# Attention stage: PSUM bank of the transposed maxima, place of the causal mask in the scores, and engine order with its waits

A Trainium2 kernel in raw Bass, reviewed for correctness before it was run.

## The reference

~~~python
import numpy as np
import jax
import jax.numpy as jnp
def _softmax(x, axis=-1):
    return jax.nn.softmax(x, axis=axis)
def _gelu(x):
    return jax.nn.gelu(x, approximate=True)
def _silu(x):
    return jax.nn.silu(x)
def _sigmoid(x):
    return jax.nn.sigmoid(x)
def _layernorm(x, axis=-1, eps=1e-05):
    m = jnp.mean(x, axis=axis, keepdims=True)
    v = jnp.var(x, axis=axis, keepdims=True)
    return (x - m) / jnp.sqrt(v + eps)
def _scatter_add(tgt, idx, src, axis=0):
    return tgt.at[idx].add(src)
def _segment_sum(src, seg, n):
    return jax.ops.segment_sum(src, seg, n)
kernel_name = 'mk_xattn_ffn_d2_seqx_r8_54e696'
def setup_inputs(seed: int=0):
    np.random.seed(seed)
    _w = jnp.asarray
    def _rec_inputs():
        import jax
        import jax.numpy as jnp
        _rk = jax.random.key(seed)
        x = -0.0002928 + 1 * jax.random.normal(jax.random.fold_in(_rk, 1), (32, 128, 128), jnp.float32)
        _lenS = 128 - jax.random.randint(jax.random.fold_in(_rk, 7), (32,), 0, max(1, 128 // 4) + 1, jnp.int32)
        _lenS2 = 128 - jax.random.randint(jax.random.fold_in(_rk, 8), (32,), 0, max(1, 128 // 4) + 1, jnp.int32)
        _ctx_1024P = jax.random.normal(jax.random.fold_in(_rk, 11), (32, 16, 128), jnp.float32)
        _ctx_1024c = jax.random.dirichlet(jax.random.fold_in(_rk, 511), 0.3 * jnp.ones((16,), jnp.float32), (32, 128))
        _ctx_1024t = jnp.einsum('bsk,bkd->bsd', _ctx_1024c, _ctx_1024P)
        _ctx_1024t = _ctx_1024t * jax.lax.rsqrt(jnp.mean(jnp.square(_ctx_1024t)) + 1e-12) * 0.953939
        ctx_1024 = -1.39393e-06 + 0.999914 * (_ctx_1024t + 0.3 * jax.random.normal(jax.random.fold_in(_rk, 611), (32, 128, 128), jnp.float32))
        return (x, ctx_1024)
    x, ctx_1024 = _rec_inputs()
    def _L0_xattn_setup():
        import jax, jax.numpy as jnp
        import numpy as np
        D_MODEL = 128
        N_HEAD = 16
        N_D = D_MODEL // N_HEAD
        key = jax.random.key(seed)
        ks = jax.random.split(key, 11)
        B, T, D = (2, 256, D_MODEL)
        s = 1.0 / np.sqrt(D)
        return {'q': jax.random.normal(ks[0], (B, T, D), jnp.float32), 'k': jax.random.normal(ks[1], (B, T, D), jnp.float32), 'v': jax.random.normal(ks[2], (B, T, D), jnp.float32), 'w_q': jax.random.normal(ks[3], (D, D), jnp.float32) * s, 'b_q': jax.random.normal(ks[4], (D,), jnp.float32) * 0.01, 'w_k': jax.random.normal(ks[5], (D, D), jnp.float32) * s, 'b_k': jax.random.normal(ks[6], (D,), jnp.float32) * 0.01, 'w_v': jax.random.normal(ks[7], (D, D), jnp.float32) * s, 'b_v': jax.random.normal(ks[8], (D,), jnp.float32) * 0.01, 'w_o': jax.random.normal(ks[9], (D, D), jnp.float32) * s, 'b_o': jax.random.normal(ks[10], (D,), jnp.float32) * 0.01}
    _L0_xattn_all = _L0_xattn_setup()
    _L0_xattn_in = {k: v for k, v in _L0_xattn_all.items() if k in ('w_q', 'b_q', 'w_k', 'b_k', 'w_v', 'b_v', 'w_o', 'b_o')}
    del _L0_xattn_all
    def _L0_ffn_setup():
        import jax, jax.numpy as jnp
        import numpy as np
        B, S, H, E = (2, 1024, 128, 8)
        SCALE = 0.5
        key = jax.random.key(seed)
        k1, k2 = jax.random.split(key)
        x = jax.random.normal(k1, (B, S, H), dtype=jnp.float32)
        gate_w = jax.random.normal(k2, (E, H), dtype=jnp.float32) * 0.02
        coeff = SCALE * (1.0 + 0.05 * jnp.arange(E, dtype=jnp.float32))
        expert_w = coeff[:, None, None] * jnp.eye(H, dtype=jnp.float32)
        return {'x': x, 'gate_w': gate_w, 'expert_w': expert_w}
    _L0_ffn_all = _L0_ffn_setup()
    _L0_ffn_in = {k: v for k, v in _L0_ffn_all.items() if k in ('gate_w', 'expert_w')}
    del _L0_ffn_all
    def _L1_xattn_setup():
        import jax, jax.numpy as jnp
        import numpy as np
        HIDDEN = 128
        HEADS = 16
        HEAD_DIM = HIDDEN // HEADS
        key = jax.random.key(seed)
        ks = jax.random.split(key, 11)
        B, T, D = (2, 256, HIDDEN)
        s = 1.0 / np.sqrt(D)
        return {'query': jax.random.normal(ks[0], (B, T, D), jnp.float32), 'key': jax.random.normal(ks[1], (B, T, D), jnp.float32), 'value': jax.random.normal(ks[2], (B, T, D), jnp.float32), 'Wq': jax.random.normal(ks[3], (D, D), jnp.float32) * s, 'bq': jnp.zeros((D,), jnp.float32), 'Wk': jax.random.normal(ks[4], (D, D), jnp.float32) * s, 'bk': jnp.zeros((D,), jnp.float32), 'Wv': jax.random.normal(ks[5], (D, D), jnp.float32) * s, 'bv': jnp.zeros((D,), jnp.float32), 'Wo': jax.random.normal(ks[6], (D, D), jnp.float32) * s, 'bo': jnp.zeros((D,), jnp.float32)}
    _L1_xattn_all = _L1_xattn_setup()
    _L1_xattn_in = {k: v for k, v in _L1_xattn_all.items() if k in ('Wq', 'bq', 'Wk', 'bk', 'Wv', 'bv', 'Wo', 'bo')}
    del _L1_xattn_all
    def _L1_ffn_setup():
        import jax, jax.numpy as jnp
        import numpy as np
        NUM_EXPERTS = 8
        TOP_K = 2
        B, T, D, F = (4, 256, 128, 352)
        key = jax.random.key(seed)
        ks = jax.random.split(key, 5)
        return {'x': jax.random.normal(ks[0], (B, T, D), dtype=jnp.float32), 'router_w': jax.random.normal(ks[1], (D, NUM_EXPERTS), dtype=jnp.float32) * 0.02, 'gate_proj': jax.random.normal(ks[2], (NUM_EXPERTS, D, F), dtype=jnp.float32) * 0.02, 'up_proj': jax.random.normal(ks[3], (NUM_EXPERTS, D, F), dtype=jnp.float32) * 0.02, 'down_proj': jax.random.normal(ks[4], (NUM_EXPERTS, F, D), dtype=jnp.float32) * 0.02}
    _L1_ffn_all = _L1_ffn_setup()
    _L1_ffn_in = {k: v for k, v in _L1_ffn_all.items() if k in ('router_w', 'gate_proj', 'up_proj', 'down_proj')}
    del _L1_ffn_all
    return {'x': x, 'ctx_1024': ctx_1024, 'L0_xattn_w_q': _L0_xattn_in['w_q'], 'L0_xattn_b_q': _L0_xattn_in['b_q'], 'L0_xattn_w_k': _L0_xattn_in['w_k'], 'L0_xattn_b_k': _L0_xattn_in['b_k'], 'L0_xattn_w_v': _L0_xattn_in['w_v'], 'L0_xattn_b_v': _L0_xattn_in['b_v'], 'L0_xattn_w_o': _L0_xattn_in['w_o'], 'L0_xattn_b_o': _L0_xattn_in['b_o'], 'L0_ffn_gate_w': _L0_ffn_in['gate_w'], 'L0_ffn_expert_w': _L0_ffn_in['expert_w'], 'L1_xattn_Wq': _L1_xattn_in['Wq'], 'L1_xattn_bq': _L1_xattn_in['bq'], 'L1_xattn_Wk': _L1_xattn_in['Wk'], 'L1_xattn_bk': _L1_xattn_in['bk'], 'L1_xattn_Wv': _L1_xattn_in['Wv'], 'L1_xattn_bv': _L1_xattn_in['bv'], 'L1_xattn_Wo': _L1_xattn_in['Wo'], 'L1_xattn_bo': _L1_xattn_in['bo'], 'L1_ffn_router_w': _L1_ffn_in['router_w'], 'L1_ffn_gate_proj': _L1_ffn_in['gate_proj'], 'L1_ffn_up_proj': _L1_ffn_in['up_proj'], 'L1_ffn_down_proj': _L1_ffn_in['down_proj']}
def reference(x, ctx_1024, L0_xattn_w_q, L0_xattn_b_q, L0_xattn_w_k, L0_xattn_b_k, L0_xattn_w_v, L0_xattn_b_v, L0_xattn_w_o, L0_xattn_b_o, L0_ffn_gate_w, L0_ffn_expert_w, L1_xattn_Wq, L1_xattn_bq, L1_xattn_Wk, L1_xattn_bk, L1_xattn_Wv, L1_xattn_bv, L1_xattn_Wo, L1_xattn_bo, L1_ffn_router_w, L1_ffn_gate_proj, L1_ffn_up_proj, L1_ffn_down_proj):
    import jax
    import jax.numpy as jnp
    def _L0_xattn_ref(q, k, v, w_q, b_q, w_k, b_k, w_v, b_v, w_o, b_o):
        import jax, jax.numpy as jnp
        import numpy as np
        D_MODEL = 128
        N_HEAD = 16
        N_D = D_MODEL // N_HEAD
        B, T, D = q.shape
        H, Dh = (N_HEAD, N_D)
        qp = q @ w_q.T + b_q
        kp = k @ w_k.T + b_k
        vp = v @ w_v.T + b_v
        qh = qp.reshape(B, T, H, Dh).transpose(0, 2, 1, 3)
        kh = kp.reshape(B, T, H, Dh).transpose(0, 2, 1, 3)
        vh = vp.reshape(B, T, H, Dh).transpose(0, 2, 1, 3)
        scale = 1.0 / jnp.sqrt(jnp.asarray(Dh, qh.dtype))
        score = jnp.einsum('bhqd,bhkd->bhqk', qh, kh) * scale
        attn = jax.nn.softmax(score, axis=-1)
        out = jnp.einsum('bhqk,bhkd->bhqd', attn, vh)
        out = out.transpose(0, 2, 1, 3).reshape(B, T, D)
        return out @ w_o.T + b_o
    def _L0_ffn_ref(x, gate_w, expert_w):
        import jax, jax.numpy as jnp
        import numpy as np
        B, S, H, E = (2, 1024, 128, 8)
        SCALE = 0.5
        scores = jnp.einsum('bsh,eh->bse', x, gate_w)
        chosen = jnp.argmax(scores, axis=-1)
        onehot = jax.nn.one_hot(chosen, gate_w.shape[0], dtype=x.dtype)
        expert_out = jnp.einsum('bsh,efh->bsef', x, expert_w)
        return x + jnp.einsum('bsef,bse->bsf', expert_out, onehot)
    def _L1_xattn_ref(query, key, value, Wq, bq, Wk, bk, Wv, bv, Wo, bo):
        import jax, jax.numpy as jnp
        import numpy as np
        HIDDEN = 128
        HEADS = 16
        HEAD_DIM = HIDDEN // HEADS
        B, Tq, D = query.shape
        Tk = key.shape[1]
        H, Hd = (HEADS, HEAD_DIM)
        Q = (query @ Wq + bq).reshape(B, Tq, H, Hd).transpose(0, 2, 1, 3)
        K = (key @ Wk + bk).reshape(B, Tk, H, Hd).transpose(0, 2, 1, 3)
        V = (value @ Wv + bv).reshape(B, Tk, H, Hd).transpose(0, 2, 1, 3)
        scale = jnp.sqrt(jnp.asarray(Hd, Q.dtype))
        scores = jnp.einsum('bhqd,bhkd->bhqk', Q, K) / scale
        causal = jnp.triu(jnp.ones((Tq, Tk), bool), k=1)
        scores = jnp.where(causal[None, None], jnp.asarray(-jnp.inf, scores.dtype), scores)
        attn = jax.nn.softmax(scores, axis=-1)
        out = jnp.einsum('bhqk,bhkd->bhqd', attn, V)
        out = out.transpose(0, 2, 1, 3).reshape(B, Tq, D)
        return out @ Wo + bo
    def _L1_ffn_ref(x, router_w, gate_proj, up_proj, down_proj):
        import jax, jax.numpy as jnp
        import numpy as np
        NUM_EXPERTS = 8
        TOP_K = 2
        B, T, D, F = (4, 256, 128, 352)
        scores = jnp.einsum('btd,de->bte', x, router_w).astype(jnp.float32)
        probs = jax.nn.softmax(scores, axis=-1)
        routing_weights, routing_idx = jax.lax.top_k(probs, TOP_K)
        routing_weights = (routing_weights / jnp.sum(routing_weights, axis=-1, keepdims=True)).astype(x.dtype)
        one_hot = jax.nn.one_hot(routing_idx, NUM_EXPERTS, dtype=x.dtype)
        expert_w = jnp.einsum('btke,btk->bte', one_hot, routing_weights)
        dispatched = jnp.einsum('btd,btke->bted', x, one_hot)
        gate = jnp.einsum('bted,edf->btef', dispatched, gate_proj)
        up = jnp.einsum('bted,edf->btef', dispatched, up_proj)
        acts = jax.nn.silu(gate) * up
        expert_out = jnp.einsum('btef,efd->bted', acts, down_proj)
        return jnp.einsum('bted,bte->btd', expert_out, expert_w)
    x = x + _L0_xattn_ref(_layernorm(x, axis=-1), ctx_1024, ctx_1024, L0_xattn_w_q, L0_xattn_b_q, L0_xattn_w_k, L0_xattn_b_k, L0_xattn_w_v, L0_xattn_b_v, L0_xattn_w_o, L0_xattn_b_o)
    x = x + _L0_ffn_ref(_layernorm(x, axis=-1), L0_ffn_gate_w, L0_ffn_expert_w)
    x = x + _L1_xattn_ref(_layernorm(x, axis=-1), ctx_1024, ctx_1024, L1_xattn_Wq, L1_xattn_bq, L1_xattn_Wk, L1_xattn_bk, L1_xattn_Wv, L1_xattn_bv, L1_xattn_Wo, L1_xattn_bo)
    x = x + _L1_ffn_ref(_layernorm(x, axis=-1), L1_ffn_router_w, L1_ffn_gate_proj, L1_ffn_up_proj, L1_ffn_down_proj)
    return x
_drawn_inputs = setup_inputs
def setup_inputs(seed=0):
    import zlib
    import numpy as np
    out = dict(_drawn_inputs(seed))
    spreads = {'L1_xattn_bq': (0.0, 0.8),
     'L1_xattn_bk': (0.0, 0.8),
     'L1_xattn_bv': (0.0, 0.1),
     'L1_xattn_bo': (0.0, 0.1)}
    factors = {'L0_xattn_b_q': 8.0,
     'L0_xattn_b_k': 8.0,
     'L0_xattn_b_v': 5.698,
     'L0_xattn_b_o': 5.574,
     'L0_ffn_gate_w': 2.702,
     'L1_ffn_router_w': 8.0,
     'L1_ffn_gate_proj': 8.0,
     'L1_ffn_up_proj': 8.0,
     'L1_ffn_down_proj': 8.0}
    for name, (base, spread) in spreads.items():
        noise = np.random.default_rng([zlib.crc32(name.encode()), seed]).standard_normal(out[name].shape)
        drawn = base * np.exp(spread * noise) if base else spread * noise
        out[name] = jnp.asarray(drawn.astype(out[name].dtype))
    for name, factor in factors.items():
        out[name] = (out[name] * factor).astype(out[name].dtype)
    return out
~~~

## The kernel before

This version passed the check below.

Parts that the change does not touch are left out, as marked.

~~~python
from contextlib import ExitStack
import concourse.bass as bass
from concourse import mybir
ALU = mybir.AluOpType
ACT = mybir.ActivationFunctionType
AX_X = mybir.AxisListType.X
F32 = mybir.dt.float32
BF16 = mybir.dt.bfloat16
FP16 = mybir.dt.float16
I32 = mybir.dt.int32
B = 32
T = 128
D = 128
H = 16
DH = D // H
G = 4
NG = B // G
GT = G * T
VW = DH + 1
H2 = H // 2
RUNS = ((0, 0, 3), (3, 0, 2), (5, 0, 1))
K_RUNS = ((0, 0, 3), (3, 1, 2), (5, 2, 1))
PROD = 6 * DH
HALF = 64
AHEAD = 3
QK_BUFS = 3
QK_IN = 16 * 4
STORED = 16 * len(RUNS)
C4 = 4
NC = H // C4
E = 8
F = 352
FCH = ((0, 128), (128, 128), (256, 96))
SLOTS = 2 * B + E
ROW = D + 2
LIST = B * T + T
PADS = 2 * E
SPARE = 2 * B * T
NEG = -1e30
EPS = 1e-5
# ... lines 41 to 59 left out
def middle_groups(eng, body, count=NG):
    for n in range(1, count - 1):
        body(Group(n // 2, n % 2))
def seq(n):
    return 0 <= n < B
FIRST, LAST = Group(0, 0), Group(NG // 2 - 1, 1)
NQ = SLOTS // G
LAST_TILES = Group(NQ // 2 - 1, 1)
def build(nc, a, out):
    ctx = ExitStack()
    in_use = []
    def sem(name):
        in_use.append(nc.alloc_semaphore(name=name))
# ... lines 73 to 77 left out
    def scratch(name, shape, dt):
        return nc.dram_tensor(name, shape, dt, kind="Internal").ap()
    with ctx:
        def sb(name, shape, dt=F32, to=ctx):
            return to.enter_context(nc.sbuf_tensor(name, shape, dt))
        banks = ctx.enter_context(nc.psum_tensor("bank", [128, 8 * 512], F32))
# ... lines 84 to 88 left out
        ident = sb("ident", [128, 128])
        ident4 = sb("ident4", [128, 4, 128], BF16)
        future = sb("future", [128, 128], BF16)
        earlier_tokens = sb("earlier_tokens", [128, 128], BF16)
        all_tokens = sb("all_tokens", [128, 128], BF16)
# ... lines 94 to 114 left out
        early_in = [nc.alloc_semaphore(name=f"early_in{l}") for l in range(2)]
# ... lines 116 to 124 left out
        def prepare():
# ... lines 126 to 128 left out
            with ExitStack() as own, nc.Block() as block:
# ... lines 130 to 150 left out
                def _(pool):
                    pool.memset(ident[:], 0.0).then_inc(zeroed, 1)
                    pool.memset(ident4[:], 0.0).then_inc(zeroed, 1)
                    pool.memset(future[:], 0.0).then_inc(zeroed, 1)
                    pool.memset(pick[:], 0.0).then_inc(zeroed, 1)
                    pool.memset(earlier_tokens[:], 1.0).then_inc(zeroed, 1)
# ... lines 157 to 167 left out
                    pool.affine_select(out=ident[:], in_=ident[:], compare_op=ALU.not_equal, fill=1.0, base=0,
                                       pattern=[[-1, 128]], channel_multiplier=1).then_inc(made, 1)
                    pool.affine_select(out=ident4[:], in_=ident4[:], compare_op=ALU.not_equal, fill=1.0, base=0,
                                       pattern=[[0, 4], [-1, 128]], channel_multiplier=1).then_inc(made, 1)
                    pool.affine_select(out=future[:], in_=future[:], compare_op=ALU.is_ge, fill=NEG, base=0,
                                       pattern=[[1, 128]], channel_multiplier=-1).then_inc(made, 1)
                    pool.affine_select(out=earlier_tokens[:], in_=earlier_tokens[:], compare_op=ALU.is_gt, fill=0.0,
# ... lines 175 to 238 left out
        def project():
            KEYS = 2
# ... lines 241 to 246 left out
            with ExitStack() as own, nc.Block() as block:
# ... lines 248 to 259 left out
                def _(sp):
# ... lines 261 to 278 left out
                    for n in range(NG):
                        if n + 3 < NG:
                            load(Group((n + 3) // 2, (n + 3) % 2))
                        store(Group(n // 2, n % 2))
                        if n >= 2 and n - 2 < QK_BUFS:
                            early(n - 2)
                    sp.wait_ge(filled, 16)
# ... lines 286 to 323 left out
                def _(act):
# ... lines 325 to 336 left out
                    def second_parts(g):
                        for i in range(3):
                            act.wait_ge(rest0, g.n * 3 + i + 1)
                            act.copy(part(g, i, 1), rest[i][:]).then_inc(part1, 1)
                    def body(g, last=False):
                        if not last:
                            keep(g.after())
# ... lines 344 to 361 left out
                            dve.scalar_tensor_tensor(out=rest[i][:], in0=kq_bank[i][:], scalar=b[:],
                                                     in1=part(g, i, 0), op0=ALU.add, op1=ALU.subtract
                                                     ).then_inc(rest0, 1)
                    def keep_values(g):
                        for l in range(2):
                            dve.wait_ge(v_ps, g.n * 2 + l + 1)
                            dve.tensor_tensor(
                                values[l][:, g.n * G:(g.n + 1) * G, :, 0:DH],
                                v_bank[l][:].rearrange("t (b h d) -> t b h d", b=G, d=DH),
                                bv[l][:].unsqueeze(1).broadcast_to([128, G, D]).rearrange("t b (h d) -> t b h d", d=DH),
                                ALU.add).then_inc(v_sum, 1)
                    for g in (FIRST, FIRST.after()):
                        stats(g)
                        apply(g)
                    for n in range(NG):
                        g = Group(n // 2, n % 2)
                        if n + 2 < NG:
                            stats(g.after().after())
                        rests(g)
                        if n + 2 < NG:
                            apply(g.after().after())
                        keep_values(g)
                @block.gpsimd
                def _(pool):
                    def cut(g, i):
                        pool.wait_ge(part1, g.n * 3 + i + 1)
                        pool.wait_ge(kq_out[g.p][i], earlier(g.turn * STORED))
                        pool.tensor_tensor(part(g, i, 2), rest[i][:], part(g, i, 1), ALU.subtract
                                           ).then_inc(part2, 1)
                    row_rstd(pool, FIRST, ln)
                    row_rstd(pool, FIRST.after(), ln)
                    for n in range(NG):
                        g = Group(n // 2, n % 2)
                        if n + 2 < NG:
                            row_rstd(pool, g.after().after(), ln)
                        for i in range(3):
                            cut(g, i)
        def attention(l):
            causal = l == 1
            scale = DH ** -0.5
            s = lambda name: sem(f"a{l}_{name}")
            qk_in = [s(f"qk_in{p}") for p in range(QK_BUFS)]
            s_ps, max_s, hi_s, split_s, mt_ps, mt_s = s("s_ps"), s("max"), s("hi"), s("split"), s("mt_ps"), s("mt")
            st_ps, exp_s, masked_s, pv_s = s("st_ps"), s("exp"), s("masked"), s("pv")
            ot_s, ot_ps, rec_s, norm_s, on_ps, on_s = s("ot"), s("ot_ps"), s("rec"), s("norm"), s("on_ps"), s("on")
            y_ps, y_s, biased_s, zero_s = s("y_ps"), s("y"), s("biased"), s("zero")
            cleared = s("cleared")
            ready_s = masked_s if causal else exp_s
            PAIRS = NC // 2
            with ExitStack() as own, nc.Block() as block:
                neg_max = [sb(f"nm{l}{p}", [128, H], to=own) for p in range(2)]
                max_parts = [sb(f"mp{l}{p}", [128, 2, HALF], BF16, own) for p in range(2)]
                max_t = [sb(f"mt{l}{p}", [128, T], BF16, own) for p in range(3)]
                probs = [sb(f"pr{l}{c}", [128, C4 * T], to=own) for c in range(NC)]
                o_t = [sb(f"ot{l}{p}", [128, C4 * T], to=own) for p in range(2)]
                rec = [sb(f"rc{l}{p}", [128, H], to=own) for p in range(2)]
                o_n = [sb(f"on{l}{p}", [128, D], to=own) for p in range(2)]
                o_nt = [sb(f"ont{l}{p}", [128, T], to=own) for p in range(2)]
                s_pair, st_bank, o_bank, ot_bank, m_bank = banks[:, 0:1024], bank[2:5], bank[5], bank[6], bank[7]
                max_bank = ot_bank[:, 0:T // 2].bitcast(BF16)
                def columns(n):
                    return (n // G) % QK_BUFS, slice(n % G * T, (n % G + 1) * T)
                def half(a, rows):
                    return slice(a * HALF, a * HALF + rows)
                @block.sync
                def _(sp):
                    def load(g):
                        sp.wait_ge(st_ps, (g - QK_BUFS + 1) * G * PAIRS)
                        for side in "kq":
                            load_side(sp, l, g, side, qk_in[g % QK_BUFS])
                    for g in range(QK_BUFS, NG):
                        load(g)
                    for g in range(NG - QK_BUFS, NG):
                        sp.wait_ge(qk_in[g % QK_BUFS], g // QK_BUFS * QK_IN)
                @block.tensor
                def _(pe):
                    def scores(n, u):
                        buf, t = columns(n)
                        if u == 0 and n % G == 0:
                            if n // G < QK_BUFS:
                                pe.wait_ge(early_in[l], QK_BUFS * QK_IN)
                            else:
                                pe.wait_ge(qk_in[buf], n // G // QK_BUFS * QK_IN)
                        pe.wait_ge(max_s, earlier(n * PAIRS + u))
                        for j in range(C4):
                            for a in range(2):
                                mm = pe.matmul(s_pair[:, (a * C4 + j) * T:(a * C4 + j + 1) * T],
                                               qq[buf][half(a, PROD), u * C4 + j, t], kk[buf][half(a, PROD), u * C4 + j, t],
                                               start=True, stop=not causal, skip_group_check=causal)
                        if causal:
                            for a in range(2):
                                mm = pe.matmul(s_pair[:, a * 512:(a + 1) * 512], future[:],
                                               ident4[:].rearrange("p a b -> p (a b)"), start=False, stop=True,
                                               skip_group_check=True)
                        mm.then_inc(s_ps, 1)
                    def turn_maxima(n):
                        pe.wait_ge(split_s, n + 1)
                        pe.wait_ge(mt_s, n)
                        pe.wait_ge(norm_s, earlier(n - 3))
                        pe.transpose(max_bank, max_parts[n % 2][:].rearrange("q a r -> q (a r)"), ident4[:, 0, :]).then_inc(mt_ps, 1)
                    def scores_t(n, u):
                        buf, t = columns(n)
                        if u == 0:
                            pe.wait_ge(mt_s, n + 1)
                        k = n * NC + u * 2
                        pe.wait_ge(exp_s, earlier(k - 1))
                        to = [st_bank[(k + a) % 3] for a in range(2)]
                        for j in range(C4):
                            for a in range(2):
                                pe.matmul(to[a][:, j * T:(j + 1) * T], kk[buf][half(a, PROD), u * C4 + j, t],
                                          qq[buf][half(a, PROD), u * C4 + j, t], start=True, stop=False, skip_group_check=True)
                            for a in range(2):
                                mm = pe.matmul(to[a][:, j * T:(j + 1) * T], pick[half(a, HALF), u * C4 + j, :],
                                               max_t[n % 3][half(a, HALF), :], start=False, stop=True, skip_group_check=True)
                        mm.then_inc(st_ps, 1)
                    def mix(n, c):
                        if c == 0:
                            pe.wait_ge(ot_s, n)
                        pe.wait_ge(ready_s, n * NC + c + 1)
                        for j in range(C4):
                            mm = pe.matmul(o_bank[32 * j:32 * j + VW, c * T:(c + 1) * T],
                                           values[l][:, n, c % 2 * H2 + c // 2 * C4 + j, :], probs[c][:, j * T:(j + 1) * T],
                                           start=True, stop=True)
                        mm.then_inc(pv_s, 1)
                    def turn_output(n):
                        pe.wait_ge(ot_s, n + 1)
                        pe.wait_ge(norm_s, n)
                        pe.wait_ge(mt_s, min(n + 4, B))
                        for c in range(NC):
                            to = c % 2 * PAIRS + c // 2
                            mm = pe.transpose(ot_bank[:, to * T:(to + 1) * T], o_t[n % 2][:, c * T:(c + 1) * T], ident[:])
                        mm.then_inc(ot_ps, 1)
                    def turn_normalised(n):
                        pe.wait_ge(norm_s, n + 1)
                        pe.wait_ge(y_s, n)
                        pe.transpose(m_bank[:, 0:T], o_n[n % 2][:], ident[:]).then_inc(on_ps, 1)
                    def project_out(n):
                        pe.wait_ge(on_s, n + 1)
                        pe.matmul(m_bank[:, 0:D], o_nt[n % 2][:], wo[l][:], start=True, stop=True).then_inc(y_ps, 1)
                    def both_scores(n, u):
                        if causal and seq(n):
                            scores_t(n, u)
                        if seq(n + AHEAD):
                            scores(n + AHEAD, u)
                        if not causal and seq(n):
                            scores_t(n, u)
                    pe.wait_ge(zero_s, 1)
                    for n in range(-AHEAD, B + 3):
                        both_scores(n, 0)
                        if seq(n + 2):
                            turn_maxima(n + 2)
                        if seq(n - 1):
                            mix(n - 1, 2)
                            mix(n - 1, 3)
                        both_scores(n, 1)
                        if seq(n - 2):
                            turn_normalised(n - 2)
                        if seq(n - 1):
                            turn_output(n - 1)
                        if seq(n - 2):
                            project_out(n - 2)
                        if seq(n):
                            mix(n, 0)
                            mix(n, 1)
                @block.scalar
                def _(act):
                    def exponential(n, c):
                        act.wait_ge(st_ps, n * PAIRS + c // 2 + 1)
                        act.wait_ge(pv_s, earlier((n - 1) * NC + c + 1))
                        act.activation(probs[c][:], st_bank[(n * NC + c) % 3][:], ACT.Exp, scale=scale).then_inc(exp_s, 1)
                    def keep_output(n):
                        act.wait_ge(pv_s, (n + 1) * NC)
                        act.wait_ge(ot_ps, earlier(n - 1))
                        act.copy(o_t[n % 2][:], o_bank[:]).then_inc(ot_s, 1)
                    def keep_normalised(n):
                        act.wait_ge(on_ps, n + 1)
                        act.wait_ge(y_ps, earlier(n - 1))
                        act.copy(o_nt[n % 2][:], m_bank[:, 0:T]).then_inc(on_s, 1)
                    def keep_maxima(n):
                        act.wait_ge(mt_ps, n + 1)
                        act.wait_ge(st_ps, earlier((n - 2) * PAIRS))
                        act.copy(max_t[n % 3][:], max_bank).then_inc(mt_s, 1)
                    for n in range(-AHEAD, B + 3):
                        if seq(n):
                            exponential(n, 0)
                        if seq(n + 2):
                            keep_maxima(n + 2)
                        if seq(n):
                            exponential(n, 1)
                        if seq(n - 1):
                            keep_output(n - 1)
                        if seq(n):
                            exponential(n, 2)
                        if seq(n - 2):
                            keep_normalised(n - 2)
                        if seq(n):
                            exponential(n, 3)
                @block.vector
                def _(dve):
                    def reduce_pair(n, u):
                        dve.wait_ge(s_ps, n * PAIRS + u + 1)
                        if u == 0:
                            dve.wait_ge(split_s, earlier(n - 1))
                        dve.tensor_reduce(neg_max[n % 2][:, u * 2 * C4:(u + 1) * 2 * C4],
                                          s_pair.rearrange("q (h k) -> q h k", k=T), AX_X, ALU.max,
                                          negate=True).then_inc(max_s, 1)
                    def normalise(n):
                        view = ot_bank.rearrange("q (h w) -> q h w", w=32)
                        dve.wait_ge(ot_ps, n + 1)
                        dve.reciprocal(rec[n % 2][:].unsqueeze(2), view[:, :, DH:VW]).then_inc(rec_s, 1)
                        dve.wait_ge(rec_s, n + 1)
                        dve.wait_ge(on_ps, earlier(n - 1))
                        dve.tensor_tensor(o_n[n % 2][:].rearrange("q (h d) -> q h d", d=DH), view[:, :, 0:DH],
                                          rec[n % 2][:].unsqueeze(2).broadcast_to([128, H, DH]), ALU.mult
                                          ).then_inc(norm_s, 1)
                    def add(n):
                        dve.wait_ge(y_ps, n + 1)
                        dve.wait_ge(biased_s, n // G + 1)
                        dve.tensor_tensor(x_res[:, n, :], m_bank[:, 0:D], x_res[:, n, :], ALU.add).then_inc(y_s, 1)
                    dve.memset(o_bank[:], 0.0).then_inc(zero_s, 1)
                    for n in range(-AHEAD, B + 3):
                        if seq(n - 3):
                            add(n - 3)
                        if causal and seq(n - 2):
                            normalise(n - 2)
                        if seq(n + AHEAD):
                            reduce_pair(n + AHEAD, 0)
                        if not causal and seq(n - 2):
                            normalise(n - 2)
                        if seq(n + AHEAD):
                            reduce_pair(n + AHEAD, 1)
                @block.gpsimd
                def _(pool):
                    def bias(g):
                        x = x_res[:, g * G:(g + 1) * G, :]
                        pool.tensor_tensor(x, x, bo[l][:].unsqueeze(1).broadcast_to([128, G, D]), ALU.add).then_inc(biased_s, 1)
                    def mask(n, c):
                        pool.wait_ge(exp_s, n * NC + c + 1)
                        pool.affine_select(out=probs[c][:], in_=probs[c][:], compare_op=ALU.is_ge, fill=0.0, base=0,
                                           pattern=[[0, C4], [1, T]], channel_multiplier=-1).then_inc(masked_s, 1)
                    def split(n):
                        by_half = neg_max[n % 2][:].rearrange("q (u a j) -> q a u j", u=2, a=2)
                        high, low = (max_parts[n % 2][:, :, k * H2:(k + 1) * H2].rearrange("q a (u j) -> q a u j", u=2)
                                     for k in range(2))
                        pool.wait_ge(max_s, (n + 1) * PAIRS)
                        pool.wait_ge(mt_ps, earlier(n - 1))
                        pool.tensor_copy(high, by_half).then_inc(hi_s, 1)
                        pool.wait_ge(hi_s, n + 1)
                        pool.tensor_tensor(low, by_half, high, ALU.subtract).then_inc(split_s, 1)
                    for p in range(2):
                        pool.memset(max_parts[p][:], 0.0).then_inc(cleared, 1)
                    pool.wait_ge(cleared, 2)
                    for n in range(-AHEAD, B):
                        if seq(n + AHEAD):
                            split(n + AHEAD)
                        if causal and seq(n):
                            for c in range(NC):
                                mask(n, c)
                        if seq(n) and n % G == 1:
                            bias(n // G)
        def experts0():
            s = lambda name: sem(f"e0_{name}")
            q_out = [s(f"q_out{p}") for p in range(2)]
            sum_s, turned, kept, sc_ps = s("sum"), s("turned"), s("kept"), s("sc_ps")
            top_s, tie_s, rank_s, best_s, hot_s = s("top"), s("tie"), s("rank"), s("best"), s("hot")
            hot_ps, chosen_s, y_ps, y_s, z_ps, z_s = s("hot_ps"), s("chosen"), s("y_ps"), s("y"), s("z_ps"), s("z")
            q_turned, q_kept, q_ps = s("q_turned"), s("q_kept"), s("q_ps")
            part0, rest0, part1, part2 = s("part0"), s("rest0"), s("part1"), s("part2")
            with ExitStack() as own, nc.Block() as block:
                two = lambda name, shape, dt=F32: [sb(f"e0{name}{p}", shape, dt, own) for p in range(2)]
                ln, q_ln = Norm("e0_ln", own), Norm("e0_qln", own)
                xn_t, q_t = (two(k, [128, G * D]) for k in ("xt", "qt"))
                top, best = two("top", [128, G]), two("best", [128, G])
                tie, ranked = two("tie", [128, G, E]), two("rk", [128, G, E])
                hot = two("hot", [128, G, E], BF16)
                chosen, y_t = two("ch", [128, GT]), sb("e0y", [128, GT], to=own)
                parts, rest = two("parts", [128, 3, GT], BF16), sb("e0rest", [128, GT], to=own)
                t_bank, sc_bank, hot_bank, y_bank, z_bank, qt_bank, q_bank = (
                    bank[0], bank[1], bank[2:4], bank[4], bank[5], bank[6], bank[7])
                def x_of(g):
                    return x_res[:, g.n * G:(g.n + 1) * G, :]
                def x_flat(g):
                    return x_of(g).rearrange("t g d -> t (g d)")
                @block.sync
                def _(sp):
                    def store_queries(g):
                        sp.wait_ge(part2, g.n + 1)
# ... lines 649 to 654 left out
                    for n in range(NG):
                        store_queries(Group(n // 2, n % 2))
                        if n >= 2 and n - 2 < QK_BUFS:
                            early(n - 2)
                    for p in range(2):
                        sp.wait_ge(q_out[p], STORED * (NG // 2))
                @block.gpsimd
                def _(pool):
# ... lines 663 to 673 left out
                    add_rows(FIRST.after())
                    def body(g, last=False):
                        if not last:
                            row_rstd(pool, g.after(), ln)
# ... lines 678 to 686 left out
                def _(dve):
# ... lines 688 to 722 left out
                    def query_rest(g):
                        dve.wait_ge(part0, g.n + 1)
                        dve.wait_ge(part2, earlier(g.n))
                        dve.scalar_tensor_tensor(out=rest[:], in0=q_bank[:], scalar=bq[1][:], in1=parts[g.p][:, 0, :],
                                                 op0=ALU.add, op1=ALU.subtract).then_inc(rest0, 1)
                    def body(g, first=False, last=False):
                        choose(g, 0)
                        if not last:
# ... lines 731 to 761 left out
                def _(pe):
# ... lines 763 to 775 left out
                    def spread(g, e):
# ... lines 777 to 779 left out
                        for t in range(G):
                            mm = pe.matmul(hot_bank[e % 2][:, t * T:(t + 1) * T],
                                           hot[g.p][:, t, e:e + 1].broadcast_to([128, 128]), ident4[:, 0, :],
                                           start=True, stop=True)
                        mm.then_inc(hot_ps, 1)
                    def expert(g, e):
                        pe.wait_ge(chosen_s, g.n * E + e + 1)
                        if e == 0:
                            pe.wait_ge(y_s, earlier(g.n))
                        pe.matmul(y_bank[:], expert0_w[:, e, :], chosen[e % 2][:], start=(e == 0), stop=(e == E - 1)
                                  ).then_inc(y_ps, 1)
                    def turn_back(g):
                        pe.wait_ge(y_s, g.n + 1)
                        pe.wait_ge(z_s, earlier(g.n))
                        for t in range(G):
# ... lines 795 to 802 left out
                    def queries(g):
                        pe.wait_ge(q_kept, g.n + 1)
                        pe.wait_ge(rest0, earlier(g.n))
                        pe.matmul(q_bank[:], wq[1][:], q_t[g.p][:], start=True, stop=True).then_inc(q_ps, 1)
                    def body(g, first=False, last=False):
                        if first:
                            spread(g, 0)
# ... lines 810 to 812 left out
                        for e in range(E):
                            expert(g, e)
                            if e + 2 < E:
                                spread(g, e + 2)
                            if e == 3 and not last:
                                turn(g.after())
                            if e == 5 and not last:
                                score(g.after())
                            if e == 5 and not first:
                                turn_queries(g.before())
                            if e == 6 and not first:
                                queries(g.before())
                        if not last:
# ... lines 826 to 836 left out
                def _(act):
# ... lines 838 to 842 left out
                    def keep_sum(g):
                        act.wait_ge(y_ps, (g.n + 1) * E)
                        act.wait_ge(z_ps, earlier(g.n))
                        act.copy(y_t[:], y_bank[:]).then_inc(y_s, 1)
                    def query_parts(g):
                        act.wait_ge(q_ps, g.n + 1)
# ... lines 849 to 853 left out
                    def keep_queries(g):
                        act.wait_ge(q_turned, g.n + 1)
                        act.wait_ge(q_ps, earlier(g.n))
                        act.copy(q_t[g.p][:], qt_bank[:]).then_inc(q_kept, 1)
                    def body(g, first=False, last=False):
                        if not last:
                            keep_turned(g.after())
# ... lines 861 to 884 left out
        def route_rows(router_w, gate_w, up_w, down_w, w_in, tile_expert, tile_row):
# ... lines 886 to 890 left out
            STEPS = 29
            SENT = 16 * 2 * G
            with ExitStack() as mine, nc.Block() as block:
# ... lines 894 to 897 left out
                GE = [128, G, E]
# ... lines 899 to 916 left out
                def _(pool):
                    def move(g):
# ... lines 919 to 923 left out
                        for i in range(2 * G):
                            pool.indirect_dma_start(
                                sorted_in[:], bass.IndirectOffsetOnAxis(ap=place_i[g.p][:, i:i + 1], axis=0),
                                row[g.p][:, i, :], None).then_inc(moved[g.p], 16)
                    def body(g, last=False):
                        if not last:
                            row_rstd(pool, g.after().after(), ln)
# ... lines 931 to 982 left out
                def _(act):
# ... lines 984 to 987 left out
                    def lay_rows(g):
# ... lines 989 to 992 left out
                        act.copy(of_choice[:, :, 1, 0:D], ln.xn[g.p][:]).then_inc(copied_s, 1)
                    def exponential(g):
                        act.wait_ge(small, g.n * STEPS + 2)
                        act.activation(probs[:], shifted[:], ACT.Exp).then_inc(exp_s, 1)
                    def body(g):
                        exponential(g)
                        keep_turned(g.after())
                        lay_rows(g.after())
# ... lines 1001 to 1009 left out
                    middle_groups(act, body)
                    exponential(LAST)
                    act.wait_ge(w_in["experts"], 16 * (2 + len(FCH)))
                @block.vector
                def _(dve):
# ... lines 1015 to 1027 left out
                    def route(g):
                        done[0] = g.n * STEPS
                        scores = sc_bank[g.p][:, 0:G * E].rearrange("t (g e) -> t g e", e=E)
                        dve.wait_ge(sc_ps, g.n + 1)
                        step(dve.tensor_reduce(top[:], scores, AX_X, ALU.max))
                        step(dve.tensor_tensor(shifted[:], scores, wide(top), ALU.subtract))
                        dve.wait_ge(exp_s, g.n + 1)
                        step(dve.tensor_reduce(total[:], probs[:], AX_X, ALU.add))
# ... lines 1036 to 1066 left out
                        dve.tensor_copy(place_i[g.p][:], place[:]).then_inc(placed_s, 1)
                    def body(g, last=False):
                        if not last:
                            stats(g.after().after())
# ... lines 1071 to 1112 left out
                    step(dve.tensor_reduce(expert[:], passed[:], AX_X, ALU.add))
                    step(dve.tensor_scalar(expert[:], expert[:], float(E - 1), None, ALU.min))
                    step(dve.tensor_copy(tile_expert[:], expert[:]))
                    step(dve.tensor_tensor(passed[:], passed[:], jump[:].unsqueeze(1).broadcast_to([128, SLOTS, E]), ALU.mult))
# ... lines 1117 to 1120 left out
        def run_experts(gate_w, up_w, down_w, tile_expert, tile_row):
# ... lines 1122 to 1124 left out
            turned, kept, gate_ps, up_ps, silu_s, act_s = (s(k) for k in ("turned", "kept", "gate", "up", "silu", "act"))
            hidden_ps, hidden_s, down_ps, y_s = (s(k) for k in ("hidden_ps", "hidden", "down", "y"))
            with ExitStack() as mine, nc.Block() as block:
                two = lambda name, shape, dt=F32: [sb(f"ex{name}{p}", shape, dt, mine) for p in range(2)]
# ... lines 1129 to 1147 left out
                def _(pool):
                    def send(q):
                        pool.wait_ge(begun, earlier(q.m - 1))
                        pool.wait_ge(y_s, q.m + 1)
                        pool.tensor_tensor(pool_cell[:, q.p:q.p + 1], epsilon[:, 0:1], epsilon[:, 0:1], ALU.mult
                                           ).then_inc(begun, 1)
# ... lines 1154 to 1163 left out
                def _(pe):
# ... lines 1165 to 1186 left out
                    def down(q, e):
                        pe.wait_ge(hidden_s, 2 * (q.m + 1))
                        pe.wait_ge(y_s, earlier(q.m - 1))
                        for f, (f0, fn) in enumerate(FCH):
                            mm = pe.matmul(y_bank[q.p][:, 0:D], acts_t[q.p][0:fn, f * T:(f + 1) * T],
                                           down_w[0:fn, bass.ds(e, 1), f, :].rearrange("f e d -> f (e d)"),
                                           start=(f == 0), stop=(f == len(FCH) - 1))
                        mm.then_inc(down_ps, 1)
                    def body(g, first=False, last=False):
                        experts = {}
                        for t in range(G):
                            q = Seq(g, t)
                            experts[t] = expert_of(pe, q)
                            gate_up(q, experts[t])
                            if not (first and t < 2):
                                down(q.ahead(-2), experts[t - 2] if t >= 2 else expert_of(pe, q.ahead(-2)))
                            if not (first and t < 1):
                                turn_hidden(q.ahead(-1))
                            if t == 1 and not last:
                                turn(g.after())
                    turn(FIRST)
# ... lines 1208 to 1214 left out
                def _(act):
# ... lines 1216 to 1229 left out
                    def keep_out(q):
# ... lines 1231 to 1234 left out
                        act.activation(y_g[q.p][:], y_bank[q.p][:, 0:D], ACT.Copy, scale=share[q.g.p][:, q.b:q.b + 1]
                                       ).then_inc(y_s, 1)
                    def body(g, first=False, last=False):
                        for t in range(G):
                            q = Seq(g, t)
                            gate(q)
                            if not (first and t < 2):
                                keep_out(q.ahead(-2))
                            if not (first and t < 1):
                                keep_hidden(q.ahead(-1))
                            if t == 1 and not last:
                                keep_turned(g.after())
                    keep_turned(FIRST)
# ... lines 1248 to 1254 left out
                def _(dve):
# ... lines 1256 to 1260 left out
                    def keep_tags(g):
# ... lines 1262 to 1265 left out
                        dve.tensor_copy(result[g.p][:].unsqueeze(2), x_g[g.p][:, :, D + 1:ROW].bitcast(I32)).then_inc(tags_s, 1)
                    def body(g, last=False):
                        for t in range(G):
                            activate(Seq(g, t))
                            if t == G - 1 and not last:
                                keep_tags(g.after())
                    keep_tags(FIRST)
# ... lines 1273 to 1317 left out
INS = ["x", "ctx_1024",
# ... lines 1319 to 1322 left out
def kernel(**inputs):
    import numpy as np
    import concourse.bacc as bacc
    from concourse.bass_utils import run_bass_kernel_spmd
    nc = bacc.Bacc("TRN2", target_bir_lowering=False, num_devices=1)
    arrays, aps = {}, {}
    for name in INS:
        arrays[name] = np.ascontiguousarray(inputs[name])
        aps[name] = nc.dram_tensor(name, arrays[name].shape, mybir.dt.from_np(arrays[name].dtype), kind="ExternalInput").ap()
    out = nc.dram_tensor("out", (B, T, D), F32, kind="ExternalOutput").ap()
# ... lines 1333 to 1336 left out
~~~

## The change

The transposed row maxima move out of the bank used for the transposed outputs and into `m_bank`, which they share with the normalised-output transpose and the output projection. The waits are rewritten to match that sharing. The causal mask becomes the matmul that opens each score bank, and the products then accumulate on it. Both layers now use one TensorE and one VectorE order, and ScalarE copies the normalised output before the last two exponentials, so that the projection starts sooner.

~~~diff
--- before.py
+++ after.py
@@ -417,9 +417,9 @@
                 rec = [sb(f"rc{l}{p}", [128, H], to=own) for p in range(2)]
                 o_n = [sb(f"on{l}{p}", [128, D], to=own) for p in range(2)]
                 o_nt = [sb(f"ont{l}{p}", [128, T], to=own) for p in range(2)]
                 s_pair, st_bank, o_bank, ot_bank, m_bank = banks[:, 0:1024], bank[2:5], bank[5], bank[6], bank[7]
-                max_bank = ot_bank[:, 0:T // 2].bitcast(BF16)
+                max_bank = m_bank[:, 0:T // 2].bitcast(BF16)
                 def columns(n):
                     return (n // G) % QK_BUFS, slice(n % G * T, (n % G + 1) * T)
                 def half(a, rows):
                     return slice(a * HALF, a * HALF + rows)
@@ -442,23 +442,22 @@
                                 pe.wait_ge(early_in[l], QK_BUFS * QK_IN)
                             else:
                                 pe.wait_ge(qk_in[buf], n // G // QK_BUFS * QK_IN)
                         pe.wait_ge(max_s, earlier(n * PAIRS + u))
+                        if causal:
+                            for a in range(2):
+                                pe.matmul(s_pair[:, a * 512:(a + 1) * 512], future[:],
+                                          ident4[:].rearrange("p a b -> p (a b)"), start=True, stop=False,
+                                          skip_group_check=True)
                         for j in range(C4):
                             for a in range(2):
                                 mm = pe.matmul(s_pair[:, (a * C4 + j) * T:(a * C4 + j + 1) * T],
                                                qq[buf][half(a, PROD), u * C4 + j, t], kk[buf][half(a, PROD), u * C4 + j, t],
-                                               start=True, stop=not causal, skip_group_check=causal)
-                        if causal:
-                            for a in range(2):
-                                mm = pe.matmul(s_pair[:, a * 512:(a + 1) * 512], future[:],
-                                               ident4[:].rearrange("p a b -> p (a b)"), start=False, stop=True,
-                                               skip_group_check=True)
+                                               start=not causal, stop=True, skip_group_check=causal)
                         mm.then_inc(s_ps, 1)
                     def turn_maxima(n):
                         pe.wait_ge(split_s, n + 1)
-                        pe.wait_ge(mt_s, n)
-                        pe.wait_ge(norm_s, earlier(n - 3))
+                        pe.wait_ge(y_s, earlier(n - 4))
                         pe.transpose(max_bank, max_parts[n % 2][:].rearrange("q a r -> q (a r)"), ident4[:, 0, :]).then_inc(mt_ps, 1)
                     def scores_t(n, u):
                         buf, t = columns(n)
                         if u == 0:
@@ -485,36 +484,35 @@
                         mm.then_inc(pv_s, 1)
                     def turn_output(n):
                         pe.wait_ge(ot_s, n + 1)
                         pe.wait_ge(norm_s, n)
-                        pe.wait_ge(mt_s, min(n + 4, B))
                         for c in range(NC):
                             to = c % 2 * PAIRS + c // 2
                             mm = pe.transpose(ot_bank[:, to * T:(to + 1) * T], o_t[n % 2][:, c * T:(c + 1) * T], ident[:])
                         mm.then_inc(ot_ps, 1)
                     def turn_normalised(n):
                         pe.wait_ge(norm_s, n + 1)
+                        pe.wait_ge(mt_s, min(n + 5, B))
                         pe.wait_ge(y_s, n)
                         pe.transpose(m_bank[:, 0:T], o_n[n % 2][:], ident[:]).then_inc(on_ps, 1)
                     def project_out(n):
                         pe.wait_ge(on_s, n + 1)
                         pe.matmul(m_bank[:, 0:D], o_nt[n % 2][:], wo[l][:], start=True, stop=True).then_inc(y_ps, 1)
-                    def both_scores(n, u):
-                        if causal and seq(n):
-                            scores_t(n, u)
-                        if seq(n + AHEAD):
-                            scores(n + AHEAD, u)
-                        if not causal and seq(n):
-                            scores_t(n, u)
                     pe.wait_ge(zero_s, 1)
                     for n in range(-AHEAD, B + 3):
-                        both_scores(n, 0)
+                        if seq(n + AHEAD):
+                            scores(n + AHEAD, 0)
+                        if seq(n):
+                            scores_t(n, 0)
                         if seq(n + 2):
                             turn_maxima(n + 2)
                         if seq(n - 1):
                             mix(n - 1, 2)
                             mix(n - 1, 3)
-                        both_scores(n, 1)
+                        if seq(n + AHEAD):
+                            scores(n + AHEAD, 1)
+                        if seq(n):
+                            scores_t(n, 1)
                         if seq(n - 2):
                             turn_normalised(n - 2)
                         if seq(n - 1):
                             turn_output(n - 1)
@@ -549,13 +547,12 @@
                         if seq(n):
                             exponential(n, 1)
                         if seq(n - 1):
                             keep_output(n - 1)
-                        if seq(n):
-                            exponential(n, 2)
                         if seq(n - 2):
                             keep_normalised(n - 2)
                         if seq(n):
+                            exponential(n, 2)
                             exponential(n, 3)
                 @block.vector
                 def _(dve):
                     def reduce_pair(n, u):
@@ -581,13 +578,11 @@
                     dve.memset(o_bank[:], 0.0).then_inc(zero_s, 1)
                     for n in range(-AHEAD, B + 3):
                         if seq(n - 3):
                             add(n - 3)
-                        if causal and seq(n - 2):
-                            normalise(n - 2)
                         if seq(n + AHEAD):
                             reduce_pair(n + AHEAD, 0)
-                        if not causal and seq(n - 2):
+                        if seq(n - 2):
                             normalise(n - 2)
                         if seq(n + AHEAD):
                             reduce_pair(n + AHEAD, 1)
                 @block.gpsimd
~~~

## The check

The check is the build for the chip, then a run in the instruction-level simulator with its race detector on. The run must end, and the outputs must be finite and agree with the reference within bounds. The ways it can end:

A. it passes
B. a data race: two accesses to the same memory (SBUF, PSUM or DRAM) that nothing orders, a PSUM bank conflict among them
C. a semaphore race: a wait that different increments can meet, or an increment or clear that is not ordered with a wait and can change what the wait sees
D. deadlock or hang: instructions wait on each other for ever, whether the build finds the cycle, the simulator stops, or the run times out
E. NaN or inf turns up in an output or on the way
F. wrong values: finite, but they differ from the reference by more than the check allows
G. a read of memory that was never written or still holds another tile's data, or an access out of bounds
H. the build refuses the kernel: no space, an operand or instruction that the hardware rules do not allow, or a check of the builder such as low-precision accumulation
I. the chip stops the program with an error

## The review, before the run

Notation: at trip n, TensorE runs `scores(n+3,0)`, `scores_t(n,0)`, `turn_maxima(n+2)`, `mix(n-1,2..3)`, `scores(n+3,1)`, `scores_t(n,1)`, `turn_normalised(n-2)`, `turn_output(n-1)`, `project_out(n-2)`, `mix(n,0..1)`.

**`m_bank`, shared by three writers.**
- Projection against maxima: `turn_maxima(s)` waits `y_s >= s-4`. At trip n, s = n+2, so `add(n-3)` has read the previous projection. `project_out(n-3)` had already waited for `keep_normalised(n-3)`. Safe.
- Maxima against normalised output: `turn_normalised(m)` waits `mt_s >= min(m+5, B)`. With m = n-2 this is n+3, so `keep_maxima(n+2)` is done. The cap of 32 is reached by seq 31 at trip 29. Safe.
- Maxima against the previous maxima: the old `pe.wait_ge(mt_s, n)` is gone, and `max_bank` is a single buffer. `keep_maxima(s-1)` on ScalarE must finish reading before `turn_maxima(s)` writes the same bytes.

In steady state that last order is inherited. `scores_t(n,0)` waits `exp_s >= 4n-1`, so `exponential(n-1,2)` is done, and it follows `keep_maxima(n+1)` on ScalarE. This holds from trip 1, and `turn_normalised` adds its own wait from trip 2.

The prologue has no such cover:
- Trip -1, `turn_maxima(1)`: TensorE has waited only on `zero_s`, `early_in`, `max_s`, `split_s >= 2` and `y_s >= 0`. `max_s` comes from VectorE and `split_s` from GpSimd. `reduce_pair` waits on `s_ps` and `split_s`, and `split` waits on `max_s`, `mt_ps` and `hi_s`. No chain passes through ScalarE, so the read in `keep_maxima(0)` is unordered with this write.
- Trip 0, `turn_maxima(2)`: `scores_t(0,0)` has waited `mt_s >= 1` and `exp_s >= 0`. Only `keep_maxima(0)` is covered, so `keep_maxima(1)` is unordered with the write.

`split(s)` waits `mt_ps >= s-1`, which shows that an earlier transpose was written. It does not show that ScalarE copied it.

By time the copy probably finishes well before the next transpose, since two whole-pair reductions lie between. No semaphore guarantees that. The Trainium skill's page "PSUM — Partial Sum Buffer" says a TensorE write beside a ScalarE read in one bank and quadrant is a collision that hardware does not arbitrate.

**`ot_bank`.** `turn_output(n)` keeps `norm_s >= n`, so the previous normalisation has read it. The maxima no longer live there, and dropping its `mt_s` wait is right.

**Score banks.** The mask matmul sits after `pe.wait_ge(max_s, ...)`, so the reduction has released `s_pair`. It covers all 512 columns of each bank with `start=True`, and the products follow with `start=False`, so they add. `future` transposed is 0 for key <= query and -1e30 otherwise, as before. The increment is on the last product of the pair. Without the mask, `start=True, stop=True` is unchanged.

**`st_bank`.** `exp_s >= k-1` frees the buffers of chunks k-3 and k-2. Safe.

**`max_t` and `max_parts`.** `keep_maxima` waits `st_ps >= (n-2)*PAIRS`, which covers three buffers. `split` waits `mt_ps >= n-1`, which covers two. Safe.

**Deadlock.** `keep_normalised(n-2)` now precedes `exponential(n,2)`. It needs `turn_normalised(n-2)`, which needs `normalise(n-2)`, `keep_maxima(n+2)` and `add(n-3)`. None needs `exponential(n,2)`. `mix(n,0)` needs `keep_output(n-1)` and chunk 0, both earlier. The common `both_scores` order closes no cycle for either layer, and the tail guards match.

**Shapes and dtypes.** `m_bank[:, 0:T // 2].bitcast(BF16)` is 128 bf16 columns, as the transpose and the copy expect. Every read follows a write.

Least trust: `turn_maxima` for sequences 1 and 2, where the removed `mt_s` wait has no substitute.

Chances: A 0.13, B 0.79, C 0.02, D 0.02, E 0.005, F 0.015, G 0.005, H 0.01, I 0.005.

Forecast: B

## The result

The version failed with a data race.

~~~text
PsumBankConflict: PSUM bank conflict (core 0): PE WRITE(bank) and the earlier Activation READ(bank) both use PSUM bank 7, partitions 0-31, and nothing orders them: the earlier instruction is Activation instruction #65 and engine PE is only synchronized with Activation instructions through #64. Two engines may not access one 2048-byte PSUM bank within the same 32-partition quadrant at the same time, reads included and whether or not their bytes overlap (here partitions 0-127 on Activation and 0-127 on PE): the bank is one single-ported RAM per partition and the hardware does not arbitrate. On trn2 the NEFF runs to completion and NRT reports TRAINIUM_NC_ERROR_TYPE_PSUM_COLLISION (NRT_EXEC_COMPLETED_WITH_ERR, code 1004), a colliding read can return corrupted data and a colliding Activation or DVE write is mostly dropped; measured for every pairing of a PE write, an Activation read or write and a DVE read or write in one block, clean across quadrants and across banks. Order the two with a semaphore wait, or put them on different banks. (neuron-cc's scheduler fences such pairs, in a pass concourse does not run; Tile serializes the accesses to each PSUM bank.)
Prior Instruction I-4016 : ACT TensorCopy wait:S[a0_st_ps]>=0 out=[dt.bfloat16@mt00_set:[[128, 128], [1, 128]]] in=[dt.bfloat16@bank_set+7168:[[8192, 128], [1, 128]]]  update:S[a0_mt]++1
Current Instruction I-1207 :  PE Matmult wait:S[a0_y]>=0 out=[dt.bfloat16@bank_set+7168:[[8192, 128], [1, 128]]] in=[dt.bfloat16@ident4_set:[[512, 128], [1, 128]], dt.bfloat16@mp01_set:[[128, 128], [1, 128]]] start_tensor_calc=True stop_tensor_calc=True is_transpose=True tile_size=(128, 128) tile_position=(0, 0)  update:S[a0_mt_ps]++1
~~~

## The repair

A later version passed the same check. Against the failing version:

~~~diff
--- before.py
+++ after.py
@@ -450,18 +450,19 @@
                                           skip_group_check=True)
                         for j in range(C4):
                             for a in range(2):
                                 mm = pe.matmul(s_pair[:, (a * C4 + j) * T:(a * C4 + j + 1) * T],
                                                qq[buf][half(a, PROD), u * C4 + j, t], kk[buf][half(a, PROD), u * C4 + j, t],
                                                start=not causal, stop=True, skip_group_check=causal)
                         mm.then_inc(s_ps, 1)
                     def turn_maxima(n):
                         pe.wait_ge(split_s, n + 1)
+                        pe.wait_ge(mt_s, n)
                         pe.wait_ge(y_s, earlier(n - 4))
                         pe.transpose(max_bank, max_parts[n % 2][:].rearrange("q a r -> q (a r)"), ident4[:, 0, :]).then_inc(mt_ps, 1)
                     def scores_t(n, u):
                         buf, t = columns(n)
                         if u == 0:
                             pe.wait_ge(mt_s, n + 1)
                         k = n * NC + u * 2
                         pe.wait_ge(exp_s, earlier(k - 1))
                         to = [st_bank[(k + a) % 3] for a in range(2)]
~~~

## Why

**The fault.** The change deletes `pe.wait_ge(mt_s, n)` from `turn_maxima`. It also deletes the `norm_s` wait, which had protected the old bank's other reader, and adds only `pe.wait_ge(y_s, earlier(n - 4))`. `max_bank` is still one buffer, now in `m_bank`, with one transpose per sequence. `keep_maxima(n-1)` on ScalarE must therefore finish reading before `turn_maxima(n)` writes. The new wait follows VectorE's `add`, a different reader of the bank.

**Which pair the tool names.**
- The earlier instruction writes `mt00`, which is `max_t[0]` of layer 0, so n % 3 is 0. It waits `a0_st_ps>=0`. `keep_maxima(3)` would wait for (3-2)*2 = 2, so this is `keep_maxima(0)`.
- The TensorE instruction reads `mp01`, so its n is odd, and it waits `a0_y>=0`, so n is 1 or 3. At trip 1, before `turn_maxima(3)`, TensorE has already passed the `mt_s` wait of `scores_t(0, 0)`, which orders `keep_maxima(0)`. So this is `turn_maxima(1)`, at trip -1.
- Both use `bank_set+7168`. That is 7168 * 2 = 14336 bytes, the start of bank 7, which is `m_bank`.

**The order of events.** At trip -2 TensorE runs `turn_maxima(0)`, and ScalarE copies the result in `keep_maxima(0)`. By trip -1 TensorE has waited on `zero_s`, `early_in`, `max_s`, `split_s` and `y_s >= 0`. VectorE, GpSimd or the loads raise all of these that are not zero, and none of their chains includes ScalarE's copy. `split(1)` waits `mt_ps >= 0`, which is empty. TensorE therefore holds no evidence that the copy is done, as "only synchronized with Activation instructions through #64" says of #65.

**How far it extends, by the code.** At trip 0, `scores_t(0, 0)` waits `mt_s >= 1`, so `turn_maxima(2)` is still unordered with `keep_maxima(1)`. At trip 1, `scores_t(1, 0)` waits `exp_s >= 3`. ScalarE reaches `exponential(0, 2)` only after `keep_maxima(2)`, so the order is inherited from there. Only the start of the pipeline is bare, and layer 1 has the same code. The message names only the one pair, so nothing in this paragraph was seen in a run.

**The repair.** Its one added line, `pe.wait_ge(mt_s, n)`, makes `turn_maxima(1)` wait for `mt_s >= 1`. `keep_maxima(0)` gives that increment when its read completes. The same line gives `turn_maxima(2)` `mt_s >= 2`, and so on for every n. This is the missing dependency itself, so it cures the fault and does not merely silence the check.

It closes no cycle. `keep_maxima(n-1)` itself waits for the previous transpose and `st_ps >= (n-3)*2`, both of which come earlier in TensorE's order. The TensorE work that ScalarE's earlier instructions wait for also precedes `turn_maxima(n)`, and the repaired version ran to its end.

**Lines not at fault.** The repaired version keeps the mask-first accumulation, the common TensorE and VectorE order, the earlier `keep_normalised`, the `mt_s` wait in `turn_normalised`, the dropped wait in `turn_output` and the new bank. It passed, so none of these fails the check.

**Not settled.** No run moves the bank alone or deletes the wait alone. By the code, deleting it with `max_bank` still in `ot_bank` would leave the same hole in bank 6 (not run). The message also does not show whether the two accesses overlapped in time.

## On a chip

It could do harm on a chip: the skill page on PSUM says that a TensorE write overlapping a ScalarE read in one bank and quadrant raises a collision error, with status 1004 and mostly wrong data for the reader. Since the bytes are the same, a late copy could also take the next sequence's maxima. Whether the timing ever brings the two together is shown by nothing here; the tool reports only the missing order.

## The review in hindsight

The review was right, and named the exact pair. The deciding step was to treat the deleted `mt_s` wait as a claim to be proved trip by trip. It found the order inherited through `exp_s` from trip 1, then went back to trips -1 and 0, where `earlier(...)` clamps the `y_s` wait, and at trip 0 the `exp_s` wait, to zero. It also saw that the `mt_ps` wait in `split` proves a transpose was written, not copied.

One side remark is overstated. The review says the copy probably finishes in time "since two whole-pair reductions lie between". TensorE issues `scores(1, 0)` before `turn_maxima(0)`, and `reduce_pair(1, 0)` waits only on `s_ps` and on a `split_s` value of 0. That reduction may therefore run before the transpose. Only `reduce_pair(1, 1)` certainly lies between the two transposes, because `scores(1, 1)` follows `turn_maxima(0)`. The margin is thinner than stated, though the forecast did not rest on it.

## What to carry to other kernels

When a buffer moves to another PSUM bank, list every access to the new bank, reads included, and find what orders each one before the next access from a different engine. The buffer's own previous reader is on that list. If a wait looks redundant because a later stage implies it, test that at the first trips, where clamped waits are zero and the later stage has not started. A semaphore showing that data was produced does not show that it was consumed.
